# The causal mask added to the row-maximum scores rebuilt as 32-row mask operands per head strip, with their setup on GpSimd and the mask matmuls on TensorE

A Trainium2 kernel in raw Bass, reviewed for correctness before it was run.

## The reference

~~~python
import numpy as np
import jax
import jax.numpy as jnp
def _softmax(x, axis=-1):
    return jax.nn.softmax(x, axis=axis)
def _gelu(x):
    return jax.nn.gelu(x, approximate=True)
def _silu(x):
    return jax.nn.silu(x)
def _sigmoid(x):
    return jax.nn.sigmoid(x)
def _layernorm(x, axis=-1, eps=1e-05):
    m = jnp.mean(x, axis=axis, keepdims=True)
    v = jnp.var(x, axis=axis, keepdims=True)
    return (x - m) / jnp.sqrt(v + eps)
def _scatter_add(tgt, idx, src, axis=0):
    return tgt.at[idx].add(src)
def _segment_sum(src, seg, n):
    return jax.ops.segment_sum(src, seg, n)
kernel_name = 'mk_prb_d1_jaxref_r8_bfec6f'
def setup_inputs(seed: int=0):
    np.random.seed(seed)
    _w = jnp.asarray
    def _L0_attn_setup():
        import jax, jax.numpy as jnp
        import numpy as np
        HEAD_NUM = 16
        NEG_BIG = 1000000.0
        key = jax.random.key(seed)
        ks = jax.random.split(key, 5)
        E = 128
        B, S = (1, 512)
        x = jax.random.normal(ks[0], (B, S, E), dtype=jnp.float32)
        W1 = jax.random.normal(ks[1], (E, 3 * E), dtype=jnp.float32) * (1.0 / np.sqrt(E))
        b1 = jax.random.normal(ks[2], (3 * E,), dtype=jnp.float32) * 0.02
        Wp = jax.random.normal(ks[3], (E, E), dtype=jnp.float32) * (1.0 / np.sqrt(E))
        bp = jax.random.normal(ks[4], (E,), dtype=jnp.float32) * 0.02
        return {'x': x, 'W1': W1, 'b1': b1, 'Wp': Wp, 'bp': bp}
    _L0_attn_in = _L0_attn_setup()
    def _L0_ffn_setup():
        import jax, jax.numpy as jnp
        import numpy as np
        TOP_K = 2
        def _ffn(x, gw, uw, dw):
            return jax.nn.silu(x @ gw.T) * (x @ uw.T) @ dw.T
        key = jax.random.key(seed)
        ks = jax.random.split(key, 8)
        w = lambda k, shape: jax.random.normal(k, shape, jnp.float32) * 0.02
        return dict(x=jax.random.normal(ks[0], (4, 256, 128), jnp.float32), gate_w=w(ks[1], (8, 128)), expert_gate=w(ks[2], (8, 352, 128)), expert_up=w(ks[3], (8, 352, 128)), expert_down=w(ks[4], (8, 128, 352)), shared_gate=w(ks[5], (352, 128)), shared_up=w(ks[6], (352, 128)), shared_down=w(ks[7], (128, 352)))
    _L0_ffn_in = _L0_ffn_setup()
    _d = {'L0_attn_x': _L0_attn_in['x'], 'L0_attn_W1': _L0_attn_in['W1'], 'L0_attn_b1': _L0_attn_in['b1'], 'L0_attn_Wp': _L0_attn_in['Wp'], 'L0_attn_bp': _L0_attn_in['bp'], 'L0_ffn_gate_w': _L0_ffn_in['gate_w'], 'L0_ffn_expert_gate': _L0_ffn_in['expert_gate'], 'L0_ffn_expert_up': _L0_ffn_in['expert_up'], 'L0_ffn_expert_down': _L0_ffn_in['expert_down'], 'L0_ffn_shared_gate': _L0_ffn_in['shared_gate'], 'L0_ffn_shared_up': _L0_ffn_in['shared_up'], 'L0_ffn_shared_down': _L0_ffn_in['shared_down']}
    _x0 = _d['L0_attn_x']
    _d['L0_attn_x'] = jax.random.normal(jax.random.fold_in(jax.random.key(seed), 1), (8, 512, 128), dtype=_x0.dtype)
    del _x0
    return _d
def reference(L0_attn_x, L0_attn_W1, L0_attn_b1, L0_attn_Wp, L0_attn_bp, L0_ffn_gate_w, L0_ffn_expert_gate, L0_ffn_expert_up, L0_ffn_expert_down, L0_ffn_shared_gate, L0_ffn_shared_up, L0_ffn_shared_down):
    def _L0_attn_ref(x, W1, b1, Wp, bp):
        import jax, jax.numpy as jnp
        import numpy as np
        HEAD_NUM = 16
        NEG_BIG = 1000000.0
        B, S, E = x.shape
        H = HEAD_NUM
        d = E // H
        dk = jnp.asarray(d, x.dtype) ** 0.5
        h = x @ W1 + b1
        h = jnp.swapaxes(h.reshape(B, S, H, 3 * d), 1, 2)
        q, k, v = (h[..., :d], h[..., d:2 * d], h[..., 2 * d:])
        w = jnp.einsum('bhqd,bhkd->bhqk', q, k) / dk
        mask = jnp.tril(jnp.ones((S, S), dtype=x.dtype))
        w = jax.nn.softmax(w * mask - (1.0 - mask) * NEG_BIG, axis=-1)
        a = jnp.einsum('bhqk,bhkd->bhqd', w, v)
        a = jnp.swapaxes(a, 1, 2).reshape(B, S, E)
        return a @ Wp + bp
    def _L0_ffn_ref(x, gate_w, expert_gate, expert_up, expert_down, shared_gate, shared_up, shared_down):
        import jax, jax.numpy as jnp
        import numpy as np
        TOP_K = 2
        def _ffn(x, gw, uw, dw):
            return jax.nn.silu(x @ gw.T) * (x @ uw.T) @ dw.T
        B, S, H = x.shape
        xf = x.reshape(-1, H)
        T = xf.shape[0]
        E = expert_gate.shape[0]
        shared = _ffn(xf, shared_gate, shared_up, shared_down)
        logits = xf @ gate_w.T
        probs = jax.nn.softmax(logits, axis=-1)
        topw, topi = jax.lax.top_k(probs, TOP_K)
        topw = topw / (topw.sum(-1, keepdims=True) + 1e-20)
        comb = jnp.zeros((T, E), xf.dtype).at[jnp.arange(T)[:, None], topi].add(topw)
        def body(acc, ws):
            gw, uw, dw, wcol = ws
            return (acc + _ffn(xf, gw, uw, dw) * wcol[:, None], None)
        routed, _ = jax.lax.scan(body, jnp.zeros_like(xf), (expert_gate, expert_up, expert_down, comb.T))
        return (shared + routed).reshape(B, S, H)
    x = L0_attn_x
    xn = _layernorm(x, axis=-1)
    x = x + _L0_attn_ref(xn, L0_attn_W1, L0_attn_b1, L0_attn_Wp, L0_attn_bp) + _L0_ffn_ref(xn, L0_ffn_gate_w, L0_ffn_expert_gate, L0_ffn_expert_up, L0_ffn_expert_down, L0_ffn_shared_gate, L0_ffn_shared_up, L0_ffn_shared_down)
    return x
_drawn_inputs = setup_inputs
def setup_inputs(seed=0):
    import zlib
    import numpy as np
    out = dict(_drawn_inputs(seed))
    spreads = {}
    factors = {'L0_attn_b1': 17.328,
     'L0_attn_bp': 15.961,
     'L0_ffn_gate_w': 8.0,
     'L0_ffn_expert_gate': 8.0,
     'L0_ffn_expert_up': 8.0,
     'L0_ffn_expert_down': 8.0,
     'L0_ffn_shared_gate': 5.959,
     'L0_ffn_shared_up': 5.908,
     'L0_ffn_shared_down': 5.937}
    for name, (base, spread) in spreads.items():
        noise = np.random.default_rng([zlib.crc32(name.encode()), seed]).standard_normal(out[name].shape)
        drawn = base * np.exp(spread * noise) if base else spread * noise
        out[name] = jnp.asarray(drawn.astype(out[name].dtype))
    for name, factor in factors.items():
        out[name] = (out[name] * factor).astype(out[name].dtype)
    return out
~~~

## The kernel before

This version passed the check below.

Parts that the change does not touch are left out, as marked.

~~~python
from contextlib import ExitStack
import concourse.bass as bass
from concourse import mybir
F32 = mybir.dt.float32
F32R = mybir.dt.float32r
BF16 = mybir.dt.bfloat16
I32 = mybir.dt.int32
U32 = mybir.dt.uint32
ALU = mybir.AluOpType
ACT = mybir.ActivationFunctionType
AX = mybir.AxisListType
P = 128
E = 128
B, S = 8, 512
T = B * S
H = 16
D = E // H
NB = S // P
NT = T // P
HG = 4
NG = H // HG
GROUPS = B * NG
NX = 8
F = 352
FC = 3
FR = F - 2 * P
NTILE = 2 * T // P + NX
SLOTS = NTILE * P
ER = E + 1
NPAIR = NTILE // 2
PR = 2 * P
FILLS = 8
NOWHERE = 4
SCALE = float(D) ** -0.5
EPS = 1e-5
NEG = -1.0e30
RSQRT_BITS = float(0x5F3759DF)
NBUF = 3
DV = D + 1
GP = 2
DW = GP * DV
STRIPS = 6
EARLY = 4
MX_PARTS = [[(3, 0)], [(2, 0)], [(1, 0), (0, 2 * P)]]
MX_DIAG = [(3 * P, 1), (2 * P, 1), (P, 2)]
NMX = 6
ST_PARTS = [[(0, 0)], [(3, 0), (1, P)], [(2, 0)]]
NST = 12
PRIME_HID, PRIME_HIDT, PRIME_Y = 1, 2, 3
def first_misc(s):
    if s % 4 == 2 and s <= 22:
        return [("q", (s + 6) // 4)]
    if s == -1:
        return [("k", 1), ("v", 0)]
    if s % 4 == 3 and s <= 23:
        return [("k", (s + 5) // 4)]
    if s % 4 == 1 and s <= 25:
        return [("v", (s + 3) // 4)]
    return []
def second_misc(s):
    if s == -1:
        return [("lg", 0)]
    if 0 <= s < B - EARLY:
        return [("xT", s + EARLY)]
    if s == 4:
        return [("lg", 1)]
    if s % 4 == 1 and 5 <= s <= 29:
        return [("feat", (s - 5) // 4)]
    if s == 10:
        return [("cnt",)]
    if s == 12:
        return [("bo",)]
    return []
def score_fills():
    order = [("xT", b) for b in range(EARLY)]
    for s in range(-2, GROUPS):
        scored = [("S", s, u) for u in (2, 3, 0, 1, 6, 7, 4, 5, 10, 11, 8, 9)] if s >= 0 else []
        order += scored[0:8] + first_misc(s) + scored[8:10] + second_misc(s) + scored[10:12]
    return {tag: i for i, tag in enumerate(order)}
def max_fills():
    order = []
    for s in range(-2, GROUPS):
        units = [("M", s + 2, u) for u in range(NMX)] if s + 2 < GROUPS else []
        order += units[0:2] + ([("T", s)] if s >= -1 else []) + units[2:]
    return {tag: i for i, tag in enumerate(order)}
ST_NO, MX_NO = score_fills(), max_fills()
ST_ALL, MX_ALL = len(ST_NO), len(MX_NO)
def attention_moe_kernel(nc, x, w_qkv, b_qkv, w_out, b_out, gate_w, e_gu, e_down, s_gu, s_down, out):
    x_tok = x.rearrange("b s e -> (b s) e")
    out_tok = out.rearrange("b s e -> (b s) e")
    sorted_x = nc.dram_tensor("sorted_x", [SLOTS, ER], F32, kind="Internal").ap()
    y_tok = nc.dram_tensor("y_tok", [NOWHERE + 2 * T, E], F32, kind="Internal").ap()
    att_T = nc.dram_tensor("att_T", [B, E, S], F32, kind="Internal").ap()
    with ExitStack() as ctx:
        def sb(name, shape, dt=F32, stack=ctx):
            return stack.enter_context(nc.sbuf_tensor(name, shape, dt))
        def ps(name, shape, stack=ctx):
            return stack.enter_context(nc.psum_tensor(name, shape, F32))
        def sem(name):
            return ctx.enter_context(nc.semaphore(name))
        ident = sb("ident", [P, P])
        ident_bf = sb("ident_bf", [P, P], BF16)
        mask_qk = sb("mask_qk", [P, 2, P], BF16)
        before = sb("before", [P, P], BF16)
        ones_bf = sb("ones_bf", [P, P], BF16)
        expert_no = sb("expert_no", [P, NX])
        ones_f = sb("ones_f", [P, NT])
        tile_start = sb("tile_start", [1, NTILE])
        wqkv = sb("wqkv", [P, 3, E])
        bqkv = sb("bqkv", [P, 3])
        wout = sb("wout", [P, E])
        bout = sb("bout", [P, 1])
        bout2 = sb("bout2", [P, 1])
        gate = sb("gate", [P, NX])
        sgu = sb("sgu", [P, 2, F])
        sdn = sb("sdn", [P, FC, E])
        xnT = sb("xnT", [P, T])
        xn_rows = sb("xn_rows", [P, NT, ER])
        slot_idx = sb("slot_idx", [P, 2, NT], U32)
        topw = sb("topw", [P, 2, NT])
        columns = sb("columns", [1, NPAIR + 2, 4], I32)
        lg = sb("lg", [P, NT, NX])
        bn = sb("bn", [P, NT, 6])
        mv = sb("mv", [P, NT, 2])
        var = sb("var", [P, NT])
        rstd = sb("rstd", [P, NT])
        newton = sb("newton", [P, NT])
        nowhere = sb("nowhere", [P, 2, 2])
        y_rows = sb("y_rows", [P, NPAIR, 2], U32)
        primed = sb("primed", [P, 4])
        last_row = sb("last_row", [32, 1])
        attn = ExitStack()
        x_all = sb("x_all", [P, NT, E], F32, attn)
        zeros = sb("zeros", [P, SLOTS // P * ER // FILLS], F32, attn)
        logit = sb("logit", [P, NT, NX], F32, attn)
        prob = sb("prob", [P, NT, NX], F32, attn)
# ... lines 137 to 163 left out
        VB = H // GP * DW
        v_wide = [sb(f"v_wide{i}", [P, NB * (GP * VB + DW)], F32, attn) for i in range(2)]
        def v_rows(i, kb, g, j):
            at0 = kb * (GP * VB + DW) + g % GP * VB + (g // GP * HG + j) * DW
            return v_wide[i][:, at0:at0 + DW]
        def v_rows_out(b):
# ... lines 170 to 176 left out
        a_T = sb("a_T", [P, S], F32, attn)
        neg_max = sb("neg_max", [P, NG, HG, NB], F32, attn)
        m_row = [sb(f"m_row{g}", [HG * NB, P], F32R, attn) for g in range(NG)]
        inv_sum = sb("inv_sum", [P, NB * HG, GP], F32, attn)
        last_rows = sb("last_rows", [32, S], F32, attn)
        attn.close()
# ... lines 183 to 204 left out
        sdn_lo = sb("sdn_lo", [P, FC, E], F32R, ffn)
        s_sig = sb("s_sig", [P, FC, S], F32, ffn)
        s_hid_lo = [sb(f"s_hid_lo{i}", [P, FC, S], F32R, ffn) for i in range(2)]
        a_in = [sb(f"a_in{i}", [P, S], F32, ffn) for i in range(2)]
        x_in = [sb(f"x_in{i}", [P, NB, E], F32, ffn) for i in range(2)]
        resT = sb("resT", [P, S], F32, ffn)
        picked = [sb(f"picked{i}", [P, 2, NB, E], F32, ffn) for i in range(2)]
        o_sb = [sb(f"o_sb{i}", [P, NB, E], F32, ffn) for i in range(2)]
        ffn.close()
        mx_pair = [ps(f"mx_pair{i}", [P, 2, S]) for i in range(2)]
        st_banks = ps("st_banks", [P, 3, S])
        av_bank = ps("av_bank", [P, S])
        bank = [mx_pair[0][:, 0, :], mx_pair[0][:, 1, :], mx_pair[1][:, 0, :], mx_pair[1][:, 1, :],
                st_banks[:, 0, :], st_banks[:, 1, :], st_banks[:, 2, :], av_bank[:]]
        x_ld = [sem(f"x_ld{b}") for b in range(B)]
        w_ld, gate_ld = sem("w_ld"), sem("gate_ld")
        rows_set, zeroed = sem("rows_set"), sem("zeroed")
        rows_ld = [sem(f"rows_ld{i}") for i in range(NBUF)]
        egu_ld = [sem(f"egu_ld{i}") for i in range(2)]
        edn_ld, egu_high, egu_split, xg_split, shared_high, shared_split = (
            sem(n) for n in ("edn_ld", "egu_high", "egu_split", "xg_split", "shared_high", "shared_split"))
        w_late = sem("w_late")
        consts, fill_done, vec_p, stat1, o_half = (sem(n) for n in ("consts", "fill_done", "vec_p", "stat1", "o_half"))
        xn_done, vec = sem("xn_done"), sem("vec")
        z_ready, e_ready, hot_ready, base_ready, routed = (
            sem(n) for n in ("z_ready", "e_ready", "hot_ready", "base_ready", "routed"))
        scattered, columns_set, vec_r, rows_numbered, y_rows_kept = (
            sem(n) for n in ("scattered", "columns_set", "vec_r", "rows_numbered", "y_rows_kept"))
        qk_first, qk_first_hi, qk_first_lo = sem("qk_first"), sem("qk_first_hi"), sem("qk_first_lo")
        qk_hi, qk_split = sem("qk_hi"), sem("qk_split")
        qk_ld = [sem(f"qk_ld{i}") for i in range(NBUF)]
        st_full, st_free, mx_full, mx_free = (sem(n) for n in ("st_full", "st_free", "mx_full", "mx_free"))
        v_cleared = sem("v_cleared")
        m_ready, masked, av_full, av_out, inv_done = (sem(n) for n in ("m_ready", "masked", "av_full", "av_out", "inv_done"))
        m_ld = [sem(f"m_ld{i}") for i in range(2)]
        t_last, a_last, f_last, aT_last, aT_st = (sem(n) for n in ("t_last", "a_last", "f_last", "aT_last", "aT_st"))
        xg_ld = [sem(f"xg_ld{i}") for i in range(2)]
        y_st = [sem(f"y_st{i}") for i in range(2)]
        xg_tr, xgT_done, gu_done, sg_done, hid_done, hid_tr, hidT_done, y_done, y_out = (
            sem(n) for n in ("xg_tr", "xgT_done", "gu_done", "sg_done", "hid_done", "hid_tr", "hidT_done", "y_done", "y_out"))
        shid_high, shid_split = sem("shid_high"), sem("shid_split")
        sgu_done, ssig_done, shid_done, res_done, res_out, o_tr, o_sum = (
            sem(n) for n in ("sgu_done", "ssig_done", "shid_done", "res_done", "res_out", "o_tr", "o_sum"))
        a_ld, r_ld = ([sem(f"{n}{i}") for i in range(2)] for n in ("a_ld", "r_ld"))
        got = [sem(f"got{i}") for i in range(2)]
        o_st = [sem(f"o_st{i}") for i in range(2)]
        block = ctx.enter_context(nc.Block())
        def half(b, par, n):
            if isinstance(b, int):
                return (b + n) // 2
            return b[1] + (par + n) // 2
        def at(b, par):
            return b if isinstance(b, int) else 2 * b[1] + par
        def shift(t, par, d):
            if isinstance(t, int):
                return t + d, (t + d) % 2
            return ("r", t[1] + (par + d) // 2), (par + d) % 2
        def sums_of(b, par):
            return o_last if isinstance(b, int) and b == B - 1 else o_sb[par]
        def res_bank_of(b):
            return bank[0] if isinstance(b, int) and b == B - 1 else bank[6]
        def held(engine, value):
            return value if isinstance(value, int) else engine.snap(value)
        def used_up(*tag):
            return ST_NO[tag] + 1
        def reduced(*tag):
            return MX_NO[tag] + 1
# ... lines 272 to 276 left out
        def _(sp):
# ... lines 278 to 283 left out
            def strips_in(b, c):
                hi, lo, strip = ((q_hi, q_lo, q_st), (k_hi, k_lo, k_st))[c]
                if b:
                    sp.wait_ge(qk_split, 2 * (b - 1) + c + 1)
                else:
                    sp.wait_ge(qk_first_lo, c + 1)
                for r, part in enumerate((hi, hi, lo) if c == 0 else (hi, lo, hi)):
                    sp.dma_start(strip[b % NBUF][r::4, :, :].bitcast(F32), part[:].bitcast(F32)).then_inc(qk_ld[b % NBUF], 16)
            def max_row_in(n):
# ... lines 293 to 318 left out
            last_rows_in(2)
            fill = SLOTS // P * ER // FILLS
            for s in range(-1, GROUPS - 1):
                max_row_in(s + 1)
# ... lines 323 to 328 left out
                if 0 <= s < FILLS // 2:
                    for i in (2 * s, 2 * s + 1):
                        sp.dma_start(sorted_x.rearrange("(p k) e -> p (k e)", p=P)[:, i * fill:(i + 1) * fill], zeros[:]).then_inc(fill_done, 16)
                if s == 5:
                    sp.dma_start(wout[:], w_out).then_inc(w_late, 16)
# ... lines 334 to 345 left out
                if s in (16, 18):
                    i = (s - 16) // 2
                    part = slice(i * NX // 2, (i + 1) * NX // 2)
                    sp.dma_start(egu_lo[:, part].bitcast(F32), e_gu[:, part]).then_inc(egu_ld[i], 16)
                if s == 20:
# ... lines 351 to 381 left out
                    sp.dma_start(picked[par][:, c], y_tok[bass.ds(row, S), :].rearrange("(n p) e -> p n e", p=P)).then_inc(got[par], 16)
            def last_out(b, par):
                n = at(b, par)
                tok = n * S if isinstance(n, int) else sp.snap(n * S)
                sp.wait_ge(o_sum, sp.snap(n + 1))
                sp.dma_start(out_tok[bass.ds(tok, S), :].rearrange("(n p) e -> p n e", p=P), sums_of(b, par)[:]).then_inc(o_st[par], 16)
            for b in range(2):
                attention_in(b, b)
                residual_in(b, b)
            for par in range(2):
                sp.wait_ge(y_st[par], 16 * NPAIR)
            for b in range(2):
                results_in(b, b)
            with sp.Fori(0, B // 2 - 1) as i:
                for par in range(2):
                    sp.wait_ge(res_done, sp.snap(at(("r", i), par) + 1))
                    attention_in(("r", i + 1), par)
                    sp.wait_ge(o_half, sp.snap(2 * at(("r", i), par) + 2))
                    residual_in(("r", i + 1), par)
                    results_in(("r", i + 1), par)
                    last_out(("r", i), par)
            for par in range(2):
                last_out(B - 2 + par, par)
            for par in range(2):
                sp.wait_ge(o_st[par], 16 * (B // 2))
        @block.gpsimd
        def _(pool):
            pool.memset(ident[:], 0.0).then_inc(vec_p, 1)
            pool.wait_ge(vec_p, 1)
            pool.affine_select(out=ident[:], in_=ident[:], compare_op=ALU.not_equal, fill=1.0, base=0,
                               pattern=[[-1, P]], channel_multiplier=1).then_inc(consts, 1)
            pool.wait_ge(consts, 1)
            pool.tensor_copy(ident_bf[:], ident[:]).then_inc(consts, 1)
            pool.memset(mask_qk[:], 0.0)
            pool.memset(before[:], 1.0)
            pool.memset(ones_f[:], 1.0)
            pool.memset(ones_bf[:], 1.0).then_inc(vec_p, 1)
            pool.wait_ge(vec_p, 2)
            pool.affine_select(out=mask_qk[:], in_=mask_qk[:], compare_op=ALU.is_ge, fill=NEG, base=0,
                               pattern=[[0, 2], [-1, P]], channel_multiplier=1)
            pool.affine_select(out=before[:], in_=before[:], compare_op=ALU.is_ge, fill=0.0, base=-1,
                               pattern=[[1, P]], channel_multiplier=-1)
            for i in range(2):
                pool.memset(v_wide[i][:], 0.0).then_inc(v_cleared, 1)
            pool.wait_ge(v_cleared, 2)
            for i in range(2):
                pool.memset(v_filled(i)[:, :, :, D], 1.0)
            pool.iota(expert_no[:], pattern=[[1, NX]], base=0, channel_multiplier=0, allow_small_or_imprecise_dtypes=True)
            pool.iota(nowhere[:], pattern=[[2, 2], [1, 2]], base=0, channel_multiplier=0, allow_small_or_imprecise_dtypes=True)
            pool.iota(tile_start[:], pattern=[[P, NTILE]], base=0, channel_multiplier=0,
                      allow_small_or_imprecise_dtypes=True).then_inc(consts, 1)
            each = [P, NT, NX]
            chain = [0]
            def link(ins):
                chain[0] += 1
                ins.then_inc(vec_r, 1)
                pool.wait_ge(vec_r, chain[0])
            def over_experts(out, t, op):
                link(pool.tensor_tensor(four[:], t[:, :, 0:4], t[:, :, 4:8], op))
                link(pool.tensor_tensor(two[:], four[:, :, 0:2], four[:, :, 2:4], op))
                link(pool.tensor_tensor(out, two[:, :, 0], two[:, :, 1], op))
            def mask_first(n):
                diag = probs[n % 2][:, 0:4, 0:P]
                pool.wait_ge(st_free, used_up("S", n, 1))
                pool.affine_select(out=diag, in_=diag, compare_op=ALU.is_ge, fill=0.0, base=0,
                                   pattern=[[0, HG], [1, P]], channel_multiplier=-1).then_inc(masked, 1)
            def mask_second_and_last(n):
                diag = probs_by_block[n % 2][:, 0:2].rearrange("p c h w -> p (c h) w")
                pool.wait_ge(st_free, used_up("S", n, 5))
                pool.affine_select(out=diag, in_=diag, compare_op=ALU.is_ge, fill=0.0, base=0,
                                   pattern=[[0, 2 * HG], [1, P]], channel_multiplier=-1).then_inc(masked, 1)
            def mask_third(n):
                diag = probs[n % 2][:, 8:10, :].rearrange("p u (h w) -> p (u h) w", h=2)[:, :, 0:P]
                pool.wait_ge(st_free, used_up("S", n, 9))
                pool.affine_select(out=diag, in_=diag, compare_op=ALU.is_ge, fill=0.0, base=0,
                                   pattern=[[0, HG], [1, P]], channel_multiplier=-1).then_inc(masked, 1)
            def split(b, c):
                hi, lo, name = ((q_hi, q_lo, "q"), (k_hi, k_lo, "k"))[c]
                n = 2 * (b - 1) + c
                pool.wait_ge(st_free, used_up(name, b))
                pool.tensor_copy(hi[:], lo[:].bitcast(F32)).then_inc(qk_hi, 1)
                pool.wait_ge(qk_hi, n + 1)
                pool.tensor_tensor(lo[:], lo[:].bitcast(F32), hi[:].bitcast(F32), ALU.subtract).then_inc(qk_split, 1)
            def sum_rows():
                pool.wait_ge(base_ready, 1)
# ... lines 467 to 476 left out
            def number_rows(c):
                pool.iota(xn_rows[:, :, E], pattern=[[P, NT]], base=NOWHERE + c * T, channel_multiplier=1,
                          allow_small_or_imprecise_dtypes=True).then_inc(rows_numbered, 1)
                pool.wait_ge(rows_numbered, c + 1)
# ... lines 481 to 517 left out
            for t in range(NPAIR):
# ... lines 519 to 526 left out
                if t % every == 0 and t // every < len(splits):
                    hi, lo, whole = splits[t // every]
                    pool.tensor_copy(hi, whole).then_inc(shared_high, 1)
                    pool.wait_ge(shared_high, t // every + 1)
                    pool.tensor_tensor(lo, whole, hi.bitcast(F32), ALU.subtract).then_inc(shared_split, 1)
            def low_parts(b, par):
                n = at(b, par)
# ... lines 534 to 542 left out
        def _(pe):
# ... lines 544 to 551 left out
            def router(half_of):
# ... lines 553 to 556 left out
                for n in range(NT // 2):
                    ins = pe.matmul(st_banks[:, i % 3, n * NX:(n + 1) * NX], xnT[:, (first + n) * P:(first + n + 1) * P], gate[:],
                                    start=(n == 0), stop=True, skip_group_check=True)
                ins.then_inc(st_full, 1)
            def project(b, c):
# ... lines 562 to 564 left out
            def project_values(b):
                i = ST_NO["v", b]
                pe.wait_ge(st_free, max(i - 2, used_up("xT", b)))
                for n in range(NB):
                    ins = pe.matmul(st_banks[:, i % 3, n * P:(n + 1) * P], xnT[:, b * S + n * P:b * S + (n + 1) * P], wqkv[:, 2, :],
                                    start=(n == 0), stop=True, skip_group_check=True)
                ins.then_inc(st_full, 1)
            def count_tokens():
# ... lines 573 to 576 left out
                pe.wait_ge(st_free, i - 2)
                pe.matmul(st_banks[:, i % 3, 0:n], before[:], chosen, start=True, stop=True, skip_group_check=True)
                pe.matmul(st_banks[:, i % 3, n:2 * n], ones_bf[:], chosen, start=False, stop=True, skip_group_check=True).then_inc(st_full, 1)
            def value_bias():
                i = ST_NO["bo",]
                pe.wait_ge(w_late, 16 * 5)
                pe.wait_ge(st_free, i - 2)
                pe.matmul(st_banks[:, i % 3, 0:1], wout[:], bqkv[:, 2:3], start=True, stop=True).then_inc(st_full, 1)
            def features(b):
                i = ST_NO["feat", b]
                pe.wait_ge(mx_free, reduced("T", NG * b + NG + 1))
                pe.wait_ge(st_free, i - 2)
                for k in range(NB):
                    ins = pe.transpose(st_banks[:, i % 3, k * P:(k + 1) * P], a_tok[:, k, :], ident[:])
                ins.then_inc(st_full, 1)
            def max_scores(n, u):
                i = MX_NO["M", n, u]
                b, g = divmod(n, NG)
                buf = b % NBUF
                if u == 0 and g == 0:
                    pe.wait_ge(qk_ld[buf], loads(b))
                    if b < NBUF:
                        pe.wait_ge(rows_ld[buf], 32)
                if i >= 2:
                    pe.wait_ge(mx_free, i - 1)
                for c, (qb, lo) in enumerate(MX_PARTS[u // 2]):
                    w = (qb + 1) * P
                    for k in range(2):
                        j = 2 * (u % 2) + k
                        pe.matmul(mx_pair[i % 2][:, k, lo:lo + w], q_st[buf][32 * j:32 * j + 31, g, qb * P:(qb + 1) * P],
                                  k_st[buf][32 * j:32 * j + 31, g, 0:w], start=(c == 0), stop=False, skip_group_check=True)
            def max_masks(n, u):
                i = MX_NO["M", n, u]
                lo, blocks = MX_DIAG[u // 2]
                for k in range(2):
                    ins = pe.matmul(mx_pair[i % 2][:, k, lo:lo + blocks * P], ident_bf[:], mask_qk[:, 0:blocks, :],
                                    start=False, stop=True, skip_group_check=True)
                ins.then_inc(mx_full, 1)
            def scores(n, pair):
                b, g = divmod(n, NG)
                buf = b % NBUF
                if pair[0] == 2:
                    pe.wait_ge(m_ld[n % 2], 16 * (n // 2 + 1))
                for u in pair:
                    i = ST_NO["S", n, u]
                    pe.wait_ge(st_free, i - 2)
                parts = ST_PARTS[pair[0] // 4]
                for c, (kb, lo) in enumerate(parts):
                    w = S - kb * P
                    for u in pair:
                        i, j = ST_NO["S", n, u], u % 4
                        ins = pe.matmul(st_banks[:, i % 3, lo:lo + w], k_st[buf][32 * j:32 * j + 32, g, kb * P:(kb + 1) * P],
                                        q_st[buf][32 * j:32 * j + 32, g, kb * P:S], start=(c == 0), stop=True, skip_group_check=True)
                        if c == len(parts) - 1:
                            ins.then_inc(st_full, 1)
            def values(n, kb):
                b, g = divmod(n, NG)
                if kb == 0:
                    pe.wait_ge(masked, 3 * n + 1)
                    pe.wait_ge(st_free, used_up("v", b))
                    if n >= GP and n % GP == 0:
                        pe.wait_ge(av_out, n // GP)
                if kb == 1:
                    pe.wait_ge(masked, 3 * n + 2)
                if kb == 2:
                    pe.wait_ge(masked, 3 * n + 3)
                w = S - kb * P
                for j in range(HG):
                    dst = av_bank[32 * j:32 * j + DW, kb * P:S]
                    if kb == 0:
                        src = probs[n % 2][:, j, :]
                    elif kb == 1:
                        dst, src = dst.rearrange("p (c w) -> p c w", w=P), probs_by_block[n % 2][:, 1:4, j, :]
                    elif kb == 2:
                        src = probs[n % 2][:, 8 + j // 2, j % 2 * w:(j % 2 + 1) * w]
                    else:
                        src = probs_by_block[n % 2][:, 0, j, :]
                    ins = pe.matmul(dst, v_rows(b % 2, kb, g, j), src, start=(kb == 0 and n % GP == 0), stop=(kb == 2), skip_group_check=True)
                if kb == 2:
                    ins.then_inc(av_full, 1)
            def turn(s):
                i = MX_NO["T", s]
                pe.wait_ge(mx_free, i - 1)
                if s + 1 < GROUPS:
                    pe.wait_ge(mx_free, reduced("M", s + 1, NMX - 1))
                    ins = pe.transpose(mx_pair[i % 2][0:HG * NB, 0, 0:P], neg_max[:, (s + 1) % NG].rearrange("p h n -> p (h n)"), ident[:])
                if paired(s):
                    pe.wait_ge(av_out, s // GP)
                    for k in range(NB):
                        ins = pe.transpose(mx_pair[i % 2][:, 1, k * P:(k + 1) * P], av_sb[:, k * P:(k + 1) * P], ident[:])
                ins.then_inc(mx_full, 1)
            pe.wait_ge(consts, 1)
# ... lines 669 to 671 left out
            pe.matmul(av_bank[:], wqkv[:, 0, :], xnT[:, 0:S], start=True, stop=True).then_inc(qk_first, 1)
            pe.matmul(mx_pair[1][:, 0, :], wqkv[:, 1, :], xnT[:, 0:S], start=True, stop=True).then_inc(qk_first, 1)
            for b in range(1, EARLY):
                x_transposes(b)
# ... lines 676 to 753 left out
            def x_step(t, par):
                n = at(t, par)
                pe.wait_ge(xg_ld[par], 16 * (half(t, par, 0) + 1))
                for k in range(2):
                    ins = pe.transpose(xgT_bank[:, k * P:(k + 1) * P], xg[par][:, k, 0:E], ident[:])
                ins.then_inc(xg_tr, 1)
            def gate_up(par, cols, step):
                pe.wait_ge(xg_split, step)
                hi, lo = (w[:].rearrange("p x a f -> p (x a f)") for w in (egu_hi, egu_lo))
                for k in range(2):
                    g, u = g_bank[k][:, 0:F], u_bank[k][:, 0:F]
                    gate_cols, up_cols = bass.ds(cols[k], F), bass.ds(cols[k] + F, F)
                    pe.matmul(g, xgT_hi[par][:, k, :], hi[:, gate_cols], start=True, stop=False)
                    pe.matmul(g, xgT_hi[par][:, k, :], lo[:, gate_cols], start=False, stop=False)
                    pe.matmul(u, xgT_hi[par][:, k, :], hi[:, up_cols], start=True, stop=False)
                    pe.matmul(u, xgT_hi[par][:, k, :], lo[:, up_cols], start=False, stop=False)
                    pe.matmul(g, xgT_lo[par][:, k, :], hi[:, gate_cols], start=False, stop=True)
                    pe.matmul(u, xgT_lo[par][:, k, :], hi[:, up_cols], start=False, stop=True).then_inc(gu_done, 1)
            def down(par, cols, step):
                pe.wait_ge(hidT_done, step)
# ... lines 774 to 822 left out
            pe.wait_ge(w_late, 16 * 5)
            after_gate_up(0, 0, True, True, False)
            after_gate_up(1, 1, True, True, True)
            with pe.Fori(1, NPAIR // 2 - 1) as i:
# ... lines 827 to 829 left out
            def shared_up(t, par, chunks=range(FC)):
                n = at(t, par)
                for c in chunks:
# ... lines 833 to 836 left out
                    for a in range(2):
                        dst, cols = bank[2 * c + a][0:m, :], slice(c * P, c * P + m)
                        pe.matmul(dst, sgu_hi[:, a, cols], xn_hi[:, tok], start=True, stop=False)
                        pe.matmul(dst, sgu_hi[:, a, cols], xn_lo[:, tok], start=False, stop=False)
                        ins = pe.matmul(dst, sgu_lo[:, a, cols], xn_hi[:, tok], start=False, stop=True)
                    ins.then_inc(sgu_done, 1)
            def shared_down(t, par):
                n = at(t, par)
                res_bank = res_bank_of(t)
                if not (isinstance(n, int) and n in (0, B - 1)):
                    pe.wait_ge(res_out, n)
                rows = [slice(0, min(P, F - c * P)) for c in range(FC)]
                for c, r in enumerate(rows):
                    pe.wait_ge(shid_high, FC * n + c + 1)
                    pe.matmul(res_bank[:], sdn_hi[r, c, :], s_hid_hi[par][r, c, :], start=(c == 0), stop=False)
                    pe.matmul(res_bank[:], sdn_lo[r, c, :], s_hid_hi[par][r, c, :], start=False, stop=False)
                pe.wait_ge(a_ld[par], 16 * (half(t, par, 0) + 1))
                pe.matmul(res_bank[:], wout[:], a_in[par][:], start=False, stop=False)
                for c, r in enumerate(rows):
                    pe.wait_ge(shid_split, FC * n + c + 1)
                    ins = pe.matmul(res_bank[:], sdn_hi[r, c, :], s_hid_lo[par][r, c, :], start=False, stop=(c == FC - 1))
                ins.then_inc(res_done, 1)
            def back_to_tokens(t, par):
# ... lines 860 to 869 left out
            shared_up(0, 0, range(2))
            after_gate_up(NPAIR, NPAIR % 2, False, False, True)
            shared_up(0, 0, range(2, FC))
            shared_up(1, 1)
# ... lines 874 to 883 left out
        def _(act):
# ... lines 885 to 888 left out
            def first_high(c):
                act.wait_ge(qk_first, c + 1)
                act.activation((q_hi, k_hi)[c][:], (av_bank[:], mx_pair[1][:, 0, :])[c], ACT.Identity, bias=bqkv[:, c:c + 1]).then_inc(qk_first_hi, 1)
            def whole(b, c):
                i = ST_NO["qk"[c], b]
# ... lines 894 to 922 left out
            def exponents(n, units):
                for u in units:
# ... lines 925 to 927 left out
                    if u < 4:
                        dst = probs[n % 2][:, u, :]
                    elif u < 8:
                        dst, src = probs_by_block[n % 2][:, :, u - 4, :], src.rearrange("p (c w) -> p c w", w=P)
                    else:
                        dst = probs[n % 2][:, 8 + (u - 8) // 2, u % 2 * w:(u % 2 + 1) * w]
                        src = src[:, 0:w]
                    act.activation(dst, src, ACT.Exp, scale=SCALE).then_inc(st_free, 1)
            def results_out_of(n):
                act.wait_ge(av_full, n + 1)
# ... lines 938 to 997 left out
            def result(t, par):
                n = at(t, par)
                act.wait_ge(y_done, n + 1)
                if not (isinstance(n, int) and n < 2):
                    act.wait_ge(y_st[par], 16 * 2 * half(t, par, 0))
                act.activation(y_sb[par][:].rearrange("p k e -> p (k e)"), y_bank[:, 0:2 * E], ACT.Copy).then_inc(y_out, 1)
            def expert_step(t, par, has_t, has_next, has_1):
# ... lines 1005 to 1015 left out
            act.activation(a_T[:], bank[6], ACT.Copy).then_inc(aT_last, 1)
            expert_step(0, 0, False, True, False)
            expert_step(1, 1, True, True, True)
            with act.Fori(1, NPAIR // 2 - 1) as i:
# ... lines 1020 to 1057 left out
        def _(dve):
# ... lines 1059 to 1069 left out
            def normal_rows(b):
                q = slice(b * NB, (b + 1) * NB)
                dve.wait_ge(x_ld[b], 16)
                for n in range(b * NB, (b + 1) * NB):
# ... lines 1074 to 1088 left out
            def first_low(c):
                src, hi, lo = ((av_bank[:], q_hi, q_lo), (mx_pair[1][:, 0, :], k_hi, k_lo))[c]
                dve.wait_ge(qk_first_hi, c + 1)
                dve.scalar_tensor_tensor(out=lo[:], in0=src, scalar=bqkv[:, c:c + 1], in1=hi[:].bitcast(F32),
                                         op0=ALU.add, op1=ALU.subtract).then_inc(qk_first_lo, 1)
            each = [P, NT, NX]
# ... lines 1095 to 1139 left out
            def maxima(n, u):
                i = MX_NO["M", n, u]
                g, h = n % NG, 2 * (u % 2)
                dve.wait_ge(mx_full, i + 1)
                for qb, lo in MX_PARTS[u // 2]:
                    ins = dve.tensor_reduce(neg_max[:, g, h:h + 2, qb], mx_pair[i % 2][:, :, lo:lo + (qb + 1) * P], AX.X, ALU.max, negate=True)
                ins.then_inc(mx_free, 1)
            def normalise(n, o):
                b, g = divmod(n, NG)
                g -= 1
                rows = o.rearrange("p (m c) -> p m c", c=32)[:, :, 0:DW].rearrange("p m (t c) -> p m t c", c=DV)
                dve.reciprocal(inv_sum[:], rows[:, :, :, D]).then_inc(inv_done, 1)
                dve.wait_ge(inv_done, n // GP + 1)
                if g == 0 and b:
# ... lines 1154 to 1220 left out
            def result_rows(t, par):
                n = at(t, par)
                dve.wait_ge(xg_ld[par], 16 * (half(t, par, 0) + 1))
                dve.tensor_tensor(y_rows[:, bass.ds(n, 1), :].rearrange("p o k -> p (o k)"), xg[par][:, :, E], nowhere[:, par], ALU.max).then_inc(y_rows_kept, 1)
            x_low(0, 0)
# ... lines 1226 to 1266 left out
            def add_choices(t, par):
                n = at(t, par)
                dve.wait_ge(r_ld[par], 16 * (half(t, par, 0) + 1))
                dve.wait_ge(got[par], 16 * 2 * (half(t, par, 0) + 1))
                if not (isinstance(n, int) and n in (0, 1, B - 1)):
                    dve.wait_ge(o_st[par], 16 * half(t, par, 0))
                for c in range(2):
                    if c == 1:
# ... lines 1275 to 1296 left out
_OUTS = [((B, S, E), "float32")]
def kernel(L0_attn_x, L0_attn_W1, L0_attn_b1, L0_attn_Wp, L0_attn_bp, L0_ffn_gate_w, L0_ffn_expert_gate,
# ... lines 1299 to 1321 left out
    for name, a in laid_out.items():
        a = np.ascontiguousarray(a)
        arrays[f"in_{name}"] = a
        args[name] = nc.dram_tensor(f"in_{name}", a.shape, mybir.dt.from_np(a.dtype), kind="ExternalInput").ap()
    (shape, dtype), = _OUTS
    out = nc.dram_tensor("out_0", shape, mybir.dt.from_np(np.dtype(dtype)), kind="ExternalOutput").ap()
# ... lines 1328 to 1331 left out
~~~

## The change

The causal mask for the row-maximum pass was added with a full 128-row identity matmul against a bf16 triangle. The new version gives each 32-partition strip its own small pair of operands, `mask_q` and `mask_k`, so that the mask matmul uses the same row tile as the scores it follows, and the two heads of a unit can run side by side. Each of the 32 rows serves an even and an odd query of one 64-query half. Powers of two (`FAR`, `NEAR`, `ODD`) keep the two apart, so two passes over halves cover the 128 queries of a diagonal block.

~~~diff
--- before.py
+++ after.py
@@ -32,9 +32,12 @@
 FILLS = 8
 NOWHERE = 4
 SCALE = float(D) ** -0.5
 EPS = 1e-5
-NEG = -1.0e30
+HALF = P // 2
+ROWS = 32
+BIG, SMALL = 40, 46
+FAR, NEAR, ODD = -2.0 ** (2 * BIG + SMALL), -2.0 ** BIG, 2.0 ** -(BIG + SMALL)
 RSQRT_BITS = float(0x5F3759DF)
 NBUF = 3
 DV = D + 1
 GP = 2
@@ -99,9 +102,10 @@
         def sem(name):
             return ctx.enter_context(nc.semaphore(name))
         ident = sb("ident", [P, P])
         ident_bf = sb("ident_bf", [P, P], BF16)
-        mask_qk = sb("mask_qk", [P, 2, P], BF16)
+        mask_q = sb("mask_q", [P, 2, P], BF16)
+        mask_k = sb("mask_k", [P, 2, 2, P], BF16)
         before = sb("before", [P, P], BF16)
         ones_bf = sb("ones_bf", [P, P], BF16)
         expert_no = sb("expert_no", [P, NX])
         ones_f = sb("ones_f", [P, NT])
@@ -234,8 +238,9 @@
         qk_hi, qk_split = sem("qk_hi"), sem("qk_split")
         qk_ld = [sem(f"qk_ld{i}") for i in range(NBUF)]
         st_full, st_free, mx_full, mx_free = (sem(n) for n in ("st_full", "st_free", "mx_full", "mx_free"))
         v_cleared = sem("v_cleared")
+        mask_set = sem("mask_set")
         m_ready, masked, av_full, av_out, inv_done = (sem(n) for n in ("m_ready", "masked", "av_full", "av_out", "inv_done"))
         m_ld = [sem(f"m_ld{i}") for i in range(2)]
         t_last, a_last, f_last, aT_last, aT_st = (sem(n) for n in ("t_last", "a_last", "f_last", "aT_last", "aT_st"))
         xg_ld = [sem(f"xg_ld{i}") for i in range(2)]
@@ -411,15 +416,26 @@
             pool.affine_select(out=ident[:], in_=ident[:], compare_op=ALU.not_equal, fill=1.0, base=0,
                                pattern=[[-1, P]], channel_multiplier=1).then_inc(consts, 1)
             pool.wait_ge(consts, 1)
             pool.tensor_copy(ident_bf[:], ident[:]).then_inc(consts, 1)
-            pool.memset(mask_qk[:], 0.0)
+            pool.memset(mask_q[:], 0.0)
+            pool.memset(mask_k[:], 0.0)
             pool.memset(before[:], 1.0)
             pool.memset(ones_f[:], 1.0)
             pool.memset(ones_bf[:], 1.0).then_inc(vec_p, 1)
             pool.wait_ge(vec_p, 2)
-            pool.affine_select(out=mask_qk[:], in_=mask_qk[:], compare_op=ALU.is_ge, fill=NEG, base=0,
-                               pattern=[[0, 2], [-1, P]], channel_multiplier=1)
+            for j in range(HG):
+                q, k = mask_q[ROWS * j:ROWS * (j + 1)], mask_k[ROWS * j:ROWS * (j + 1)]
+                pool.affine_select(out=q, in_=q, compare_op=ALU.not_equal, fill=1.0, base=0,
+                                   pattern=[[-HALF, 2], [1, P]], channel_multiplier=-2).then_inc(mask_set, 1)
+                pool.affine_select(out=k, in_=k, compare_op=ALU.is_ge, fill=FAR, base=0,
+                                   pattern=[[HALF, 2], [0, 2], [-1, P]], channel_multiplier=2).then_inc(mask_set, 1)
+                pool.wait_ge(mask_set, 4 * j + 2)
+                pool.affine_select(out=q, in_=q, compare_op=ALU.not_equal, fill=ODD, base=-1,
+                                   pattern=[[-HALF, 2], [1, P]], channel_multiplier=-2).then_inc(mask_set, 1)
+                pool.affine_select(out=k, in_=k, compare_op=ALU.not_equal, fill=NEAR, base=-1,
+                                   pattern=[[-HALF, 2], [0, 2], [1, P]], channel_multiplier=-2).then_inc(mask_set, 1)
+            pool.wait_ge(mask_set, 4 * HG)
             pool.affine_select(out=before[:], in_=before[:], compare_op=ALU.is_ge, fill=0.0, base=-1,
                                pattern=[[1, P]], channel_multiplier=-1)
             for i in range(2):
                 pool.memset(v_wide[i][:], 0.0).then_inc(v_cleared, 1)
@@ -607,11 +623,15 @@
                                   k_st[buf][32 * j:32 * j + 31, g, 0:w], start=(c == 0), stop=False, skip_group_check=True)
             def max_masks(n, u):
                 i = MX_NO["M", n, u]
                 lo, blocks = MX_DIAG[u // 2]
-                for k in range(2):
-                    ins = pe.matmul(mx_pair[i % 2][:, k, lo:lo + blocks * P], ident_bf[:], mask_qk[:, 0:blocks, :],
-                                    start=False, stop=True, skip_group_check=True)
+                for half in range(2):
+                    for k in range(2):
+                        j = 2 * (u % 2) + k
+                        rows = slice(ROWS * j, ROWS * (j + 1))
+                        dst = mx_pair[i % 2][:, k, lo:lo + blocks * P].rearrange("p (c w) -> p c w", w=P)
+                        ins = pe.matmul(dst[:, :, half * HALF:P], mask_q[rows, half, :], mask_k[rows, half, 0:blocks, half * HALF:P],
+                                        start=False, stop=(half == 1), skip_group_check=True)
                 ins.then_inc(mx_full, 1)
             def scores(n, pair):
                 b, g = divmod(n, NG)
                 buf = b % NBUF
~~~

## The check

The check is the build for the chip, then a run in the instruction-level simulator with its race detector on. The run must end, and the outputs must be finite and agree with the reference within bounds. The ways it can end:

A. it passes
B. a data race: two accesses to the same memory (SBUF, PSUM or DRAM) that nothing orders, a PSUM bank conflict among them
C. a semaphore race: a wait that different increments can meet, or an increment or clear that is not ordered with a wait and can change what the wait sees
D. deadlock or hang: instructions wait on each other for ever, whether the build finds the cycle, the simulator stops, or the run times out
E. NaN or inf turns up in an output or on the way
F. wrong values: finite, but they differ from the reference by more than the check allows
G. a read of memory that was never written or still holds another tile's data, or an access out of bounds
H. the build refuses the kernel: no space, an operand or instruction that the hardware rules do not allow, or a check of the builder such as low-precision accumulation
I. the chip stops the program with an error

## The review, before the run

**Mask algebra.** With strip-relative partition p and half h, `mask_q` is 1.0 at query 2p+64h and `ODD` = 2^-86 at query 2p+1+64h. `mask_k` is 0 for keys up to 2p+64h, `NEAR` = -2^40 at key 2p+1+64h, and `FAR` = -2^126 beyond.
- An even query therefore gets 0 up to its diagonal, then -2^40, then -2^126.
- An odd query gets 0 below its diagonal, -2^-46 on it, and -2^40 beyond.
- All of these are normal bf16/fp32 numbers. Each query has at most one nonzero row per half, and 0 times `FAR` is a signed zero. No inf or NaN forms, and every row keeps its diagonal as a finite maximum.

Half 1 writes only keys 64..127. That suffices, because queries 64..127 see all of keys 0..63. Half 0 covers all 128 keys for queries 0..63.

**Partition index.** The construction needs `channel_multiplier` to count from the slice's first partition. If it counted absolute partitions, strips 2 and 3 would get no mask and strip 1 only part of one. The maximum is only a stabiliser, since `mask_first` and its siblings zero the future probabilities afterwards. Scores of this size would then still give the same softmax, so this cannot easily become F.

**GpSimd setup order.** Both tensors are fully memset before `ones_bf` raises `vec_p` to 2, and the selects follow `pool.wait_ge(vec_p, 2)`, as `mask_qk` did. In trip j, `pool.wait_ge(mask_set, 4 * j + 2)` asks for 2, 6, 10, 14. Exactly that many increments precede it in program order, so the second in-place selects cannot overtake the first. The final wait asks for 16 of 16. Only GpSimd touches this semaphore.

**GpSimd to TensorE.** The mask writes stand in the place of the old one, before the `v_cleared` increments and the third `consts` increment. Any wait that covered `mask_qk` also covers the new tensors. No counts on `consts`, `vec_p` or `v_cleared` change.

**PSUM banks and row tiles.** `j = 2 * (u % 2) + k` matches `max_scores`, so bank k of a unit is written only by row tile 32j, for scores and mask alike. Different row tiles go to different banks. `mx_full` rises once, on the last matmul. The skill's TensorE page says matmuls complete in program order, so that increment covers the other bank. Reuse of a pair is still guarded by `pe.wait_ge(mx_free, i - 1)`.

**Accumulation.** All mask matmuls use `start=False` on columns that the scores have just written, so they add. Units 0-1 and 2-3 mask one block at 3P and 2P. Units 4-5 mask two blocks at P, which are the diagonals of query blocks 1 and 0. `stop` is now true only in half 1. The old code also read columns whose last write had `stop=False`, with the group check skipped.

**Shapes and names.** Output `[128, blocks, 128 or 64]` matches the moving operand `[32, blocks, 128 or 64]`, and stationary is `[32, 128]`. Starts are 0/32/64/96, as in `scores`. The loop name `half` is local to `max_masks`, which never calls the outer helper `half`. `q`, `k` and `j` are local to the GpSimd block. No visible use of `NEG` or `mask_qk` remains.

**Space.** Mask storage grows from 512 to 1536 bytes per partition. It sits in the persistent stack ahead of both `attn` and `ffn`, so the overlaps between those stacks keep their relative offsets. The total is not visible. Persistent tensors come to about 45 KB and the visible attention tensors are large, so 1 KiB is probably, though not provably, available.

**Least trust.** The build deserves the least: the SBUF total, and the three-dimensional `affine_select` pattern `[[HALF, 2], [0, 2], [-1, P]]` on 32-partition slices. Apart from the two `mask_k` selects, the visible selects use at most two pattern dimensions. It matches the tensor's three free dimensions, and nothing shown forbids it.

Chances: A 84%, B 3%, C 1%, D 1%, E 1%, F 2%, G 1%, H 6%, I 1%.

Forecast: A

## The result

The version passed the check.

## An earlier try

An earlier version of this change failed with a data race:

~~~text
RaceCondition: Serialization hazard (Pool instruction with Q7 core 0 reading SBUF partitions 96-111 then Pool instruction with Q7 core 6 reading SBUF partitions 96-111): the earlier instruction is Pool instruction #29 and engine Pool is only synchronized with Pool instructions through #27 when the current instruction issues; two Q7 cores both reading, or both writing, the same 16 SBUF partitions at the same time can corrupt data and hang the Pool engine (seen on trn2 hardware). Make the Pool engine wait for the earlier instruction's completion before it issues the current one.
Earlier instruction:
I-536 :  PL TensorScalarAffineSelect out=[dt.bfloat16@mask_k_set+49152:[[512, 32], [1, 512]]] in=[R[Pool_val_-746586112_537], dt.bfloat16@mask_k_set+49152:[[512, 32], [1, 512]]] base=-1 pattern=[[-64, 2], [0, 2], [1, 128]] channel_multiplier=-2 compare_op=AluOpType.not_equal fill_value=nan  update:S[mask_set]++1
Current instruction:
I-539 :  PL TensorScalarAffineSelect out=[dt.bfloat16@before_set:[[128, 128], [1, 128]]] in=[R[Pool_zero], dt.bfloat16@before_set:[[128, 128], [1, 128]]] base=-1 pattern=[[1, 128]] channel_multiplier=-1 compare_op=AluOpType.is_ge fill_value=nan 
~~~

From that version to this one:

~~~diff
--- before.py
+++ after.py
@@ -428,18 +428,19 @@
                 pool.affine_select(out=q, in_=q, compare_op=ALU.not_equal, fill=1.0, base=0,
                                    pattern=[[-HALF, 2], [1, P]], channel_multiplier=-2).then_inc(mask_set, 1)
                 pool.affine_select(out=k, in_=k, compare_op=ALU.is_ge, fill=FAR, base=0,
                                    pattern=[[HALF, 2], [0, 2], [-1, P]], channel_multiplier=2).then_inc(mask_set, 1)
                 pool.wait_ge(mask_set, 4 * j + 2)
                 pool.affine_select(out=q, in_=q, compare_op=ALU.not_equal, fill=ODD, base=-1,
                                    pattern=[[-HALF, 2], [1, P]], channel_multiplier=-2).then_inc(mask_set, 1)
                 pool.affine_select(out=k, in_=k, compare_op=ALU.not_equal, fill=NEAR, base=-1,
                                    pattern=[[-HALF, 2], [0, 2], [1, P]], channel_multiplier=-2).then_inc(mask_set, 1)
+            pool.wait_ge(mask_set, 4 * HG)
             pool.affine_select(out=before[:], in_=before[:], compare_op=ALU.is_ge, fill=0.0, base=-1,
                                pattern=[[1, P]], channel_multiplier=-1)
             for i in range(2):
                 pool.memset(v_wide[i][:], 0.0).then_inc(v_cleared, 1)
             pool.wait_ge(v_cleared, 2)
             for i in range(2):
                 pool.memset(v_filled(i)[:, :, :, D], 1.0)
             pool.iota(expert_no[:], pattern=[[1, NX]], base=0, channel_multiplier=0, allow_small_or_imprecise_dtypes=True)
             pool.iota(nowhere[:], pattern=[[2, 2], [1, 2]], base=0, channel_multiplier=0, allow_small_or_imprecise_dtypes=True)
~~~

## Why

The earlier try decides the riskiest place, the mask setup on GpSimd. The shown difference between it and the passing version is one line, `pool.wait_ge(mask_set, 4 * HG)`.

The message names `mask_k_set+49152` with a row of 512 elements. 49152 / 512 = 96, so this is trip j = 3. `base=-1` and the three-part pattern mark it as that trip's second `k` select. The last wait before it was `pool.wait_ge(mask_set, 4 * j + 2)`, which is 14 and covers everything up to the first `k` select of that trip. Two selects follow, which fits "only synchronized with Pool instructions through #27" and an earlier instruction numbered #29.

The next Pool instruction was the `before` select. It touches another tensor, so no bytes are shared. The hazard lies in the cores: core 0 reads partitions 96-111 for the 32-partition slice, and core 6 reads them for the full-width select. The Trainium skill's "GPSIMD Engine Reference" says that consecutive Pool instructions are not a barrier between the cores. The new wait asks for 16, and the four trips give 4 × 4 = 16, so it is met exactly when the last slice is done. A count of 14 there would leave the reported hazard (not run). A count of 17 would never be met (not run).

The other Pool edges hold as follows.
- **Full-width memsets to slices.** The core assignment changes here too. `pool.wait_ge(vec_p, 2)` orders it, because the increment sits on `ones_bf`, the last memset. Moving the `mask_k` memset below that line would leave it uncovered (not run).
- **First to second select in a trip.** `4 * j + 2` covers both first selects and all earlier trips.
- **Trip to trip.** No wait stands at the boundary. The strips are disjoint and start at multiples of 32, so selects of different strips share no group of 16 partitions. The earlier try drew no complaint before the `before` select.

On TensorE, `j = 2 * (u % 2) + k` is the same in `max_scores` and `max_masks`, so scores and mask reach bank k through one row tile. The skill's "PSUM — Partial Sum Buffer" reports an error when different row tiles write one bank and quadrant at once. Dropping `2 * (u % 2)` would set that up on odd units with the same operand values, since every strip holds the same mask (not run).

`start=False` adds onto columns the scores have just written. `mx_full` rises once, on the last matmul, so its count against `maxima` is unchanged.

In the numbers, 1 × `FAR` is -2^126, `ODD` × `FAR` and 1 × `NEAR` give -2^40 on forbidden keys, and `ODD` × `NEAR` leaves -2^-46 on an odd diagonal. All are finite. If the comparison also masked equality, query 0 would lose its only key. Its maximum would fall to about -2^40 and the exponent would overflow (not run).

The evidence does not settle three things. The pass does not prove the mask exact: the maximum only stabilises, and later selects zero the future probabilities, so a mask that is too weak could pass. The TensorE wait that covers the mask setup is not among the printed lines; the clean race detector vouches for it. No timing is shown, so the gain from side-by-side tiles is open.

## On a chip

The pass leaves open whether the chip carries products as large as 2^126 and factors as small as 2^-86 through the bf16 mask matmul as the simulator does, and nothing shown settles that. The Q7 core hazard is reported by the tool message as seen on trn2 hardware. The wait that closes it has been checked only in the simulator.

## The review in hindsight

The forecast was right. The mask algebra, the `mask_set` counts and the row-tile match carried it, and the counts hold.

There is one real flaw. On the Pool setup the review wrote "The final wait asks for 16 of 16", and its only reason for the `mask_set` waits was that "the second in-place selects cannot overtake the first". It looked at bytes, and by bytes the last wait is idle, because the `before` select shares none with `mask_k`. It never asked which Q7 core serves which partitions when a 32-partition slice is followed by a 128-partition select. That wait is the line that separates the pass from the earlier data race, yet least trust went to the build. The cue was in the code: a wait on both mask tensors directly in front of an instruction that reads neither.

The review was careful to say that a weak mask would not show in the outputs. The result does not change that.

## What to carry to other kernels

When a full-width GpSimd instruction is broken into partition slices, check every edge where the slicing changes, even between unrelated tensors. Two Q7 cores can then read or write the same 16 partitions at once; program order does not order them, and the tool message asks for a wait on the earlier instruction's completion. Count that wait up to the last slice, not up to the last data dependence.
